# A change to a kernel

A Trainium2 kernel in raw Bass. Each change is traced through the code before it is run; then its result is given, and at the end why.

## The inputs

From the reference program:

~~~python
kernel_name = 'mk_lm_tower_d1_tok_ids1024_r4_67f6c7'
~~~

The reference program's inputs, by name, type and shape:

~~~text
x: int32 [64, 128]
L0_tok_domain_map: int32 [50257]
L0_tok_emb_table: float32 [50257, 256]
L0_tok_W_exp: float32 [8, 32, 256]
L0_tok_W_proj: float32 [8, 256, 32]
L0_attn_beta: float32 [16]
L0_attn_Wq: float32 [256, 256]
L0_attn_bq: float32 [256]
L0_attn_Wk: float32 [256, 256]
L0_attn_bk: float32 [256]
L0_attn_Wv: float32 [256, 256]
L0_attn_bv: float32 [256]
L0_attn_Wo: float32 [256, 256]
L0_attn_bo: float32 [256]
L0_ffn_Wg: float32 [256, 8]
L0_ffn_bg: float32 [8]
L0_ffn_We: float32 [256, 256]
L0_ffn_be: float32 [256]
~~~

## The kernel

This version passes the check below. Parts that the changes do not touch are left out, as marked.

~~~python
import concourse.bass as bass
from concourse import mybir
from contextlib import ExitStack
FP32 = mybir.dt.float32
BF16 = mybir.dt.bfloat16
INT32 = mybir.dt.int32
ALU = mybir.AluOpType
ACT = mybir.ActivationFunctionType
AX = mybir.AxisListType
SEQ, BATCH = 64, 128
DIM = 256
VOCAB = 50257
# ... lines 13 to 15 left out
N_EXP = 8
LN_EPS = 1e-5
TOKENS = SEQ * BATCH
TILE = 128
CHUNK = 2 * TILE
N_CHUNK = TOKENS // CHUNK
BLOCK = 32
BLOCKS = TILE // BLOCK
HALVES = DIM // 128
QUAD_HEADS = HEADS // 4
C_IDENT, C_MASK, C_SLOT, C_DOMAIN, C_END = 0, 128, 160, 164, 166
class Chunk:
    def __init__(self, offset, j=None):
# ... lines 29 to 37 stand in the diff
    for n in range(FIRST_STEP, LOOP_FROM):
        peeled(n)
    with engine.Fori(0, (LOOP_TO - LOOP_FROM) // 2) as j:
        for s in range(2):
            step(lambda lag: Chunk(LOOP_FROM + s + lag, j))
    for n in range(LOOP_TO, LAST_STEP + 1):
        peeled(n)
# ... lines 45 to 52 stand in the diff
    with ctx:
        def sb(name, shape, dt=FP32):
            return ctx.enter_context(nc.sbuf_tensor(name, shape, dt))
        def sem(name):
            return ctx.enter_context(nc.semaphore(name))
        const_sb = sb("const_sb", [128, C_END])
        ident = const_sb[:, C_IDENT:C_IDENT + 128]
        causal = const_sb[:, C_MASK:C_MASK + BLOCK]
        slot_mask = const_sb[:, C_SLOT:C_SLOT + 4]
# ... lines 62 to 64 left out
        w_exp_sb = sb("w_exp_sb", [128, HALVES, DIM])
        w_proj_sb = sb("w_proj_sb", [128, HALVES, DIM])
        wq_sb = sb("wq_sb", [128, HALVES, DIM])
        wk_sb = sb("wk_sb", [128, HALVES, DIM])
        wv_sb = sb("wv_sb", [128, HALVES, DIM])
        wo_sb = sb("wo_sb", [128, HALVES, DIM])
        wf_sb = sb("wf_sb", [128, HALVES, DIM + N_EXP])
        columns_sb = sb("columns_sb", [128, 4, HALVES])
        bq_sb, bk_sb, bv_sb, beta_sb = (columns_sb[:, n, :] for n in range(4))
        q_scale = sb("q_scale", [128, HALVES])
        q_bias = sb("q_bias", [128, HALVES])
        N_BIAS = 2 * DIM + N_EXP
        bias_row = sb("bias_row", [1, N_BIAS])
        bias_rest = sb("bias_rest", [1, N_BIAS])
        bias_rest2 = sb("bias_rest2", [1, N_BIAS])
        bias_parts = sb("bias_parts", [128, N_BIAS], BF16)
# ... lines 81 to 83 left out
        def pair(name, shape, dt=FP32):
            return [sb(f"{name}{p}", shape, dt) for p in range(2)]
        id_sb = pair("id_sb", [128, 2], INT32)
        dom_int = pair("dom_int", [128, 2], INT32)
        dom_bf = pair("dom_bf", [128, 2], BF16)
        base = pair("base", [128, 2, DIM])
        base_t = pair("base_t", [128, HALVES, CHUNK])
        dom_row = pair("dom_row", [128, CHUNK])
        expert_t = pair("expert_t", [128, HALVES, CHUNK])
        h1 = pair("h1", [128, 2, DIM])
        xn1 = pair("xn1", [128, 2, DIM])
        xn1_t = pair("xn1_t", [128, HALVES, CHUNK])
# ... lines 96 to 102 stand in the diff
        probs = pair("probs", [128, 16, BLOCK])
        probs_n = pair("probs_n", [128, 16, BLOCK])
        probs_t = [[sb(f"probs_t{p}{t}", [128, 16, BLOCK]) for t in range(2)] for p in range(2)]
        score_max = pair("score_max", [128, 16])
        prob_sum = pair("prob_sum", [128, 16])
        prob_inv = pair("prob_inv", [128, 16])
        ctx_t = pair("ctx_t", [128, HALVES, CHUNK])
        h2 = pair("h2", [128, 2, DIM])
        xn2 = pair("xn2", [128, 2, DIM])
        xn2_t = pair("xn2_t", [128, HALVES, CHUNK])
        out_sb = pair("out_sb", [128, 2, DIM])
        gate_max = pair("gate_max", [128, 2])
        gate_shift = pair("gate_shift", [128, 2, N_EXP])
        gate_exp = pair("gate_exp", [128, 2, N_EXP])
        gate_sum = pair("gate_sum", [128, 2])
        gate_best = pair("gate_best", [128, 2])
        ln = []
        for w in (1, 2):
            ln.append(dict(
                raw=pair(f"ln{w}_raw", [128, 2, 6]), stat=pair(f"ln{w}_stat", [128, 2, 2]),
                var=pair(f"ln{w}_var", [128, 2]), rstd=pair(f"ln{w}_rstd", [128, 2]),
                mr=pair(f"ln{w}_mr", [128, 2]), shift=pair(f"ln{w}_shift", [128, 2])))
# ... lines 125 to 139 stand in the diff
        s_passed = sem("passed")
        s_setup_v, s_setup_g, s_setup_a, s_setup_p = (sem(n) for n in ("setup_vector", "setup_pool", "setup_act",
                                                                       "setup_pe"))
# ... lines 143 to 149 stand in the diff
            sem(n) for n in ("base_turned", "dom_spread", "expert_done", "tok_done", "xn1_turned"))
        q_done, k_done, v_done, scores_done, ctx_done, attn_done, xn2_turned, ffn_done = (
            sem(n) for n in ("q_done", "k_done", "v_done", "scores_done", "ctx_done", "attn_done", "xn2_turned",
                             "ffn_done"))
        base_t_saved, dom_saved, xn1_saved, xn1_t_saved, k_saved, v_saved, exp_done, ctx_saved, xn2_saved, \
            xn2_t_saved, gate_exp_done = (
                sem(n) for n in ("base_t_saved", "dom_saved", "xn1_saved", "xn1_t_saved", "k_saved", "v_saved",
                                 "exp_done", "ctx_saved", "xn2_saved", "xn2_t_saved", "gate_exp_done"))
        expert_masked, h1_saved, q_saved, k_spread, scores_masked, max_done, sum_done, inv_done, probs_turned, \
            h2_saved, gate_max_done, gate_shifted, gate_sum_done, gate_ready, out_saved = (
                sem(n) for n in ("expert_masked", "h1_saved", "q_saved", "k_spread", "scores_masked", "max_done",
                                 "sum_done", "inv_done", "probs_turned", "h2_saved", "gate_max_done",
                                 "gate_shifted", "gate_sum_done", "gate_ready", "out_saved"))
        ln_raw = [sem(f"ln{w}_raw_done") for w in (1, 2)]
        ln_stat = [sem(f"ln{w}_stat_done") for w in (1, 2)]
        scores_shifted, probs_scaled = sem("scores_shifted"), sem("probs_scaled")
        ln_var = [sem(f"ln{w}_var_done") for w in (1, 2)]
        ln_rstd = [sem(f"ln{w}_rstd_done") for w in (1, 2)]
        ln_mr = [sem(f"ln{w}_mr_done") for w in (1, 2)]
        ln_shift = [sem(f"ln{w}_shift_done") for w in (1, 2)]
        def stand_alone(engine, c):
            if not isinstance(c.k, int):
                engine.sem_inc(s_passed, 1)
# ... lines 173 to 176 left out
        def _(sp):
            def load_ids(c):
                wait_past(sp, base_in[c.par], 32 * c.pair)
                wait_past(sp, dom_in[c.par], 32 * c.pair)
                stand_alone(sp, c)
                sp.dma_start(id_sb[c.par][:, :], ids_by_chunk[c.k]).then_inc(ids_in[c.par], 16)
            load_ids(Chunk(0))
            load_ids(Chunk(1))
            sp.dma_start(const_sb[:, :], consts).then_inc(s_consts, 16)
            sp.dma_start(columns_sb[:, :, :], columns).then_inc(s_columns, 16)
            sp.dma_start(w_exp_sb[:, :, :], w_exp.rearrange("(a p) m -> p a m", p=128)).then_inc(s_wexp, 16)
            sp.dma_start(w_proj_sb[:, :, :], w_proj.rearrange("(a p) m -> p a m", p=128)).then_inc(s_wproj, 16)
            for w, dst in ((wq, wq_sb), (wk, wk_sb), (wv, wv_sb)):
                sp.dma_start(dst[:, :, :], w.rearrange("(a p) m -> p a m", p=128)).then_inc(s_qkvw, 16)
            sp.dma_start(wo_sb[:, :, :], wo.rearrange("(a p) m -> p a m", p=128)).then_inc(s_wof, 16)
            sp.dma_start(wf_sb[:, :, 0:DIM], we.rearrange("(a p) m -> p a m", p=128)).then_inc(s_wof, 16)
# ... lines 193 to 217 stand in the diff
            run_steps(sp, step)
            for p in range(2):
                sp.wait_ge(out_stored[p], 16 * (N_CHUNK // 2))
        @block.gpsimd
        def _(pool):
            def gather(c):
                pool.wait_ge(ids_in[c.par], 16 * c.pair + 16)
                wait_past(pool, h1_saved, c.k - 1)
                wait_past(pool, dom_cast, c.k - 1)
                stand_alone(pool, c)
                for t in range(2):
                    pool.indirect_dma_start(base[c.par][:, t, :], None, emb_table,
                                            bass.IndirectOffsetOnAxis(id_sb[c.par][:, t:t + 1], 0))\
                        .then_inc(base_in[c.par], 16)
# ... lines 232 to 234 left out
            def cast_domains(c):
                pool.wait_ge(dom_in[c.par], 32 * c.pair + 32)
                wait_past(pool, dom_spread, c.k - 1)
                stand_alone(pool, c)
                pool.tensor_copy(dom_bf[c.par][:, :], dom_int[c.par][:, :]).then_inc(dom_cast, 1)
            def layernorm_scalars(w, c):
                L, p = ln[w], c.par
                pool.wait_ge(ln_stat[w], c.k + 1)
                wait_past(pool, xn1_saved if w == 0 else xn2_saved, c.k - 1)
                pool.tensor_tensor(L["var"][p][:, :], L["stat"][p][:, :, 1], eps[:, :], ALU.add)\
                    .then_inc(ln_var[w], 1)
                pool.wait_ge(ln_var[w], c.k + 1)
                pool.tensor_tensor(L["rstd"][p][:, :], L["var"][p][:, :], minus_half[:, :], ALU.pow)\
                    .then_inc(ln_rstd[w], 1)
                pool.wait_ge(ln_rstd[w], c.k + 1)
                pool.tensor_tensor(L["mr"][p][:, :], L["stat"][p][:, :, 0], L["rstd"][p][:, :], ALU.mult)\
                    .then_inc(ln_mr[w], 1)
                pool.wait_ge(ln_mr[w], c.k + 1)
                pool.tensor_tensor(L["shift"][p][:, :], L["mr"][p][:, :], minus_one[:, :], ALU.mult)\
                    .then_inc(ln_shift[w], 1)
            def shift_scores(c, t):
                pool.wait_ge(max_done, 2 * c.k + t + 1)
                wait_past(pool, exp_done, 2 * c.k + t - 1)
                pool.tensor_tensor(shifted[t][:, :, :], scores[t][:, :, :],
                                   score_max[t][:, :].unsqueeze(2).to_broadcast([128, 16, BLOCK]),
                                   ALU.subtract).then_inc(scores_shifted, 1)
            def scale_probs(c, t):
                pool.wait_ge(inv_done, 2 * c.k + t + 1)
                wait_past(pool, probs_turned, 2 * c.k + t - 1)
                pool.tensor_tensor(probs_n[t][:, :, :], probs[t][:, :, :],
                                   prob_inv[t][:, :].unsqueeze(2).to_broadcast([128, 16, BLOCK]),
                                   ALU.mult).then_inc(probs_scaled, 1)
            gather(Chunk(0))
            gather(Chunk(1))
            for tile, value in ((minus_half, -0.5), (minus_one, -1.0), (eps, LN_EPS)):
                pool.memset(tile[:, :], value).then_inc(s_setup_g, 1)
            for p in range(2):
                pool.memset(q_t[p][:, :, :, :], 0.0).then_inc(s_setup_g, 1)
            for p in range(2):
# ... lines 274 to 292 stand in the diff
        @block.scalar
        def _(act):
            act.wait_ge(s_columns, 16)
            act.activation(q_scale[:, :], beta_sb[:, :], ACT.Exp, scale=-1.0).then_inc(s_setup_a, 1)
            def save_base_t(c):
                act.wait_ge(base_turned, c.k + 1)
                wait_past(act, expert_done, c.k - 1)
                act.activation(base_t[c.par][:, :, :], ps_base_t, ACT.Copy).then_inc(base_t_saved, 1)
                act.wait_ge(dom_spread, c.k + 1)
                wait_past(act, expert_masked, c.k - 1)
                act.activation(dom_row[c.par][:, :], ps_dom, ACT.Copy).then_inc(dom_saved, 1)
            def normalise(w, c, src, dst, saved, turned):
                L, p = ln[w], c.par
                act.wait_ge(ln_shift[w], c.k + 1)
                wait_past(act, turned, c.k - 1)
                for t in range(2):
                    last = act.activation(dst[p][:, t, :], src[p][:, t, :], ACT.Identity,
                                          scale=L["rstd"][p][:, t:t + 1], bias=L["shift"][p][:, t:t + 1])
                last.then_inc(saved, 1)
            def save_k(c):
                act.wait_ge(k_done, c.k + 1)
                wait_past(act, k_spread, c.k - 1)
                for a in range(HALVES):
                    last = act.activation(k_t[c.par][:, a, :], ps_k[:, a, :], ACT.Identity,
                                          bias=bk_sb[:, a:a + 1])
                last.then_inc(k_saved, 1)
            def exponentials(c, t):
# ... lines 320 to 358 stand in the diff
            dve.wait_ge(s_consts, 16)
            dve.tensor_copy(ident_bf[:, :], ident)
            dve.memset(ones_bf[:, :], 1.0)
            dve.memset(bias_parts[:, :], 0.0).then_inc(s_setup_v, 1)
            dve.wait_ge(s_setup_a, 1)
            dve.tensor_scalar(q_scale[:, :], q_scale[:, :], float(D_HEAD) ** -0.5, None, ALU.mult)\
               .then_inc(s_setup_v, 1)
            dve.wait_ge(s_setup_v, 2)
            dve.tensor_tensor(q_bias[:, :], bq_sb[:, :], q_scale[:, :], ALU.mult).then_inc(s_setup_v, 1)
            dve.wait_ge(s_setup_v, 3)
# ... lines 369 to 375 stand in the diff
                dve.wait_ge(s_setup_v, 5)
                dve.tensor_tensor(bias_rest[0:1, :], bias_row[0:1, :], bias_parts[0:1, :], ALU.subtract)\
                   .then_inc(s_setup_v, 1)
                dve.wait_ge(s_setup_v, 6)
                dve.tensor_copy(bias_parts[32:33, :], bias_rest[0:1, :])
                dve.tensor_copy(bias_row[0:1, :].bitcast(BF16)[:, 0:N_BIAS], bias_rest[0:1, :])\
                   .then_inc(s_setup_v, 1)
                dve.wait_ge(s_setup_v, 7)
                dve.tensor_tensor(bias_rest2[0:1, :], bias_rest[0:1, :],
                                  bias_row[0:1, :].bitcast(BF16)[:, 0:N_BIAS], ALU.subtract)\
                   .then_inc(s_setup_v, 1)
                dve.wait_ge(s_setup_v, 8)
                dve.tensor_copy(bias_parts[64:65, :], bias_rest2[0:1, :]).then_inc(s_setup_v, 1)
            def statistics(w, c, src):
                L, p = ln[w], c.par
                wait_past(dve, ln_shift[w], c.k - 1)
                for t in range(2):
                    last = dve.bn_stats(L["raw"][p][:, t, :], src[p][:, t, :])
                last.then_inc(ln_raw[w], 1)
                dve.wait_ge(ln_raw[w], c.k + 1)
                stand_alone(dve, c)
                for t in range(2):
                    last = dve.bn_aggr(L["stat"][p][:, t, :], L["raw"][p][:, t, :])
                last.then_inc(ln_stat[w], 1)
            def sums(c, t):
                dve.wait_ge(exp_done, 2 * c.k + t + 1)
                wait_past(dve, probs_scaled, 2 * c.k + t - 1)
                dve.tensor_reduce(prob_sum[t][:, :], probs[t][:, :, :], AX.X, ALU.add).then_inc(sum_done, 1)
                dve.wait_ge(sum_done, 2 * c.k + t + 1)
                dve.reciprocal(prob_inv[t][:, :], prob_sum[t][:, :]).then_inc(inv_done, 1)
            def turn_probs(c, t):
                dve.wait_ge(probs_scaled, 2 * c.k + t + 1)
                wait_past(dve, ctx_done, c.k - 1)
                dve.transpose(probs_t[c.par][t][:, :, :], probs_n[t][:, :, :]).then_inc(probs_turned, 1)
            def mask_scores(c, t):
                dve.wait_ge(scores_done, 2 * c.k + t + 1)
                wait_past(dve, scores_shifted, 2 * c.k + t - 1)
                dve.tensor_tensor(scores[t][:, :, :], ps_scores[t],
                                  causal.unsqueeze(1).to_broadcast([128, 16, BLOCK]), ALU.add)\
                   .then_inc(scores_masked, 1)
                dve.wait_ge(scores_masked, 2 * c.k + t + 1)
                dve.tensor_reduce(score_max[t][:, :], scores[t][:, :, :], AX.X, ALU.max).then_inc(max_done, 1)
# ... lines 418 to 424 stand in the diff
                    wait_past(dve, tok_done, c.k - 1)
                    for a in range(HALVES):
                        last = dve.scalar_tensor_tensor(expert_t[c.par][:, a, :], dom_row[c.par][:, :],
# ... lines 428 to 434 stand in the diff
                       .then_inc(gate_max_done, 1)
                    dve.wait_ge(gate_max_done, c.k + 1)
# ... lines 437 to 446 stand in the diff
                       .then_inc(gate_sum_done, 1)
                    dve.wait_ge(gate_sum_done, c.k + 1)
                    dve.reciprocal(gate_best[c.par][:, :], gate_sum[c.par][:, :]).then_inc(gate_ready, 1)
                    dve.wait_ge(gate_ready, c.k + 1)
                    wait_past(dve, out_stored[c.par], 16 * c.pair)
                    for t in range(2):
# ... lines 453 to 459 stand in the diff
                        dve.wait_ge(s_setup_g, 7)
                    for a in range(HALVES):
                        for s in range(2):
                            rows = slice(64 * s, 64 * s + 64)
                            last = dve.tensor_scalar(q_t[c.par][rows, a, s, :], ps_q[rows, a, :],
                                                     q_scale[rows, a:a + 1], q_bias[rows, a:a + 1],
                                                     ALU.mult, ALU.add)
                    last.then_inc(q_saved, 1)
                    dve.wait_ge(k_saved, c.k + 1)
                    for i in range(4):
# ... lines 470 to 497 stand in the diff
        @block.tensor
        def _(pe):
            def turn(src, dst, sem_done):
                for a in range(HALVES):
                    for t in range(2):
                        last = pe.transpose(dst[:, a, t * TILE:(t + 1) * TILE],
                                            src[:, t, a * 128:(a + 1) * 128], ident)
                last.then_inc(sem_done, 1)
            def features_out(dst, weight, src_t, sem_done):
                for m in range(HALVES):
                    for a in range(HALVES):
                        last = pe.matmul(dst[:, m, :], weight[:, a, m * 128:(m + 1) * 128], src_t[:, a, :],
                                         start=(a == 0), stop=(a == HALVES - 1))
                last.then_inc(sem_done, 1)
            def tokens_out(dst, src_t, weight, sem_done, bias=None):
                for t in range(2):
                    for a in range(HALVES):
                        last = pe.matmul(dst[:, t, :], src_t[:, a, t * TILE:(t + 1) * TILE], weight[:, a, :],
                                         start=(a == 0), stop=(a == HALVES - 1 and bias is None))
                    if bias is not None:
                        last = pe.matmul(dst[:, t, :], ones_bf[:, :], bias, start=False, stop=True)
                last.then_inc(sem_done, 1)
            def bring_in(c):
                if isinstance(c.k, int) and c.k == 0:
# ... lines 522 to 561 stand in the diff
                                last = pe.matmul(
                                    ps_ctx[64 * (i % 2):64 * (i % 2) + 64, i // 2,
                                           t * TILE + b * BLOCK:t * TILE + (b + 1) * BLOCK],
# ... lines 565 to 593 stand in the diff
                            for u in range(4):
                                last = pe.matmul(ps_scores[t][32 * u:32 * u + 32, 4 * b:4 * b + 4, :],
# ... lines 596 to 614 stand in the diff
    c = np.zeros((128, C_END), np.float32)
    p = np.arange(128)
    c[:, C_IDENT:C_IDENT + 128] = np.eye(128)
    query, key = (p % BLOCK)[:, None], np.arange(BLOCK)[None, :]
    seen = (query // 16 == key // 16) & (key <= query)
    c[:, C_MASK:C_MASK + BLOCK] = np.where(seen, 0.0, -1e30)
    c[:, C_SLOT:C_SLOT + 4] = (p // D_HEAD % 4)[:, None] == np.arange(4)[None, :]
    c[:, C_DOMAIN:C_DOMAIN + 2] = (p[:, None] + 128 * np.arange(2)[None, :]) // EXPAND
    return c
def kernel(**inputs):
# ... lines 625 to 628 left out
    order = a["x"].reshape(SEQ // DILATION, DILATION, BATCH).transpose(2, 1, 0).reshape(N_CHUNK, 2, 128)
    in_ctx_order = a["L0_attn_Wo"].T.reshape(4, 4, D_HEAD, DIM).transpose(1, 0, 2, 3).reshape(DIM, DIM)
    bv_in_ctx_order = a["L0_attn_bv"].reshape(4, 4, D_HEAD).transpose(1, 0, 2).reshape(DIM)
    wv_in_quad_order = a["L0_attn_Wv"].T.reshape(DIM, 4, 4, D_HEAD).transpose(0, 1, 3, 2).reshape(DIM, DIM)
    per_feature = [a["L0_attn_bq"], a["L0_attn_bk"], bv_in_ctx_order, np.repeat(a["L0_attn_beta"], D_HEAD)]
    arrays = {
        "ids": order.transpose(0, 2, 1).reshape(N_CHUNK * 128, 2),
        "domain_map": a["L0_tok_domain_map"].reshape(VOCAB, 1),
        "emb_table": a["L0_tok_emb_table"],
        "w_exp": a["L0_tok_W_exp"].reshape(DIM, DIM).T,
        "w_proj": a["L0_tok_W_proj"].transpose(0, 2, 1).reshape(DIM, DIM),
        "wq": a["L0_attn_Wq"].T, "wk": a["L0_attn_Wk"].T, "wv": wv_in_quad_order, "wo": in_ctx_order,
        "columns": np.stack([x.reshape(HALVES, 128).T for x in per_feature], 1),
# ... lines 642 to 649 left out
    out = nc.dram_tensor("out", (TOKENS, DIM), FP32, kind="ExternalOutput").ap()
# ... lines 651 to 653 left out
    return got.reshape(BATCH, DILATION, SEQ // DILATION, DIM).transpose(2, 1, 0, 3).reshape(SEQ, BATCH, DIM)
~~~

## The check

Each version is built for the chip and then run in the instruction-level simulator with its race detector on. The run must end, and the outputs must be finite and agree with the reference within bounds. A version can fail by a data race, a semaphore race, a deadlock, NaN or inf, wrong values, a read of memory that it has not written, or a refusal by the build. The simulator fills memory that was never written with NaN and refuses most reads of bytes that still belong to an earlier tile. The race detector takes semaphore waits and drains, with what follows from them, as order. Queue order serves between TensorE's matmuls and transposes, except in the row-tile case below; on another engine it does not order a compute instruction's write after an earlier compute instruction's read, whatever the distance. It also counts as data races, when nothing orders them, two engines on one PSUM bank and 32-partition quadrant, reads included; two matmuls from different row tiles of one tiling mode into one bank and quadrant; and two Pool instructions in which different Q7 cores both read or both write the same 16 partitions, the cores being counted from each operand's start partition. A wait on an engine's compute instruction covers its earlier compute instructions. Most reads of SBUF or PSUM bytes last written under another tensor's name are refused, padding included.

## Change 1, to the kernel above

~~~diff
--- before.py
+++ after.py
@@ -29,9 +29,9 @@
         self.par = offset % 2
         self.k = offset if j is None else 2 * j + offset
         self.pair = offset // 2 if j is None else j + offset // 2
-LEAD_IN, ENTER, QKV, CTX, FFN, OUT = 1, 0, -1, -2, -3, -4
+LEAD_IN, ENTER, CTX, TURN, FFN = 1, 0, -1, -2, -3
 LOOP_FROM, LOOP_TO = 6, 30
-FIRST_STEP, LAST_STEP = -1, N_CHUNK - 1 - OUT
+FIRST_STEP, LAST_STEP = -1, N_CHUNK - 1 - FFN
 def run_steps(engine, step):
     def peeled(n):
         step(lambda lag: Chunk(n + lag) if 0 <= n + lag < N_CHUNK else None)
@@ -45,8 +45,8 @@
 def wait_past(engine, sem, count):
     if not isinstance(count, int) or count > 0:
         engine.wait_ge(sem, count)
-def at_most_all(count):
-    return min(count, N_CHUNK) if isinstance(count, int) else count
+def at_most_all(count, per_chunk=1):
+    return min(count, per_chunk * N_CHUNK) if isinstance(count, int) else count
 def build_lm_tower(nc, ids, domain_map, emb_table, w_exp, w_proj, wq, wk, wv, wo, bo, wg, bg, we, be,
                    columns, consts, out):
     ctx = ExitStack()
@@ -96,7 +96,6 @@
         q_t = pair("q_t", [128, HALVES, 2, CHUNK])
         k_t = pair("k_t", [128, HALVES, CHUNK])
         k_slots = pair("k_slots", [128, HALVES, 4, CHUNK])
-        v_sb = pair("v_sb", [128, 2, DIM])
         v_diag = pair("v_diag", [128, 2, BLOCKS, DIM])
         scores = pair("scores", [128, 16, BLOCK])
         shifted = pair("shifted", [128, 16, BLOCK])
@@ -125,15 +124,14 @@
         ps = ctx.enter_context(nc.psum_tensor("ps", [128, 8, 512], FP32))
         def halves(bank):
             return ps[:, bank, :].rearrange("p (a n) -> p a n", a=2)
-        ps_xn1_t, ps_attn = halves(0), halves(0)
-        ps_expert, ps_xn2_t = halves(1), halves(1)
-        ps_q, ps_k = halves(2), halves(3)
-        ps_scores = [ps[:, 2 + t, :].rearrange("p (m t) -> p m t", t=BLOCK) for t in range(2)]
-        ps_ctx, ps_base_t = halves(4), halves(4)
-        ps_ffn = ps[:, 5:7, 0:DIM + N_EXP]
-        ps_tok = halves(6)
-        ps_v = halves(7)
-        ps_dom = ps[:, 7, 0:CHUNK]
+        ps_expert, ps_xn1_t = halves(0), halves(0)
+        ps_base_t, ps_attn = halves(1), halves(1)
+        ps_dom, ps_v = ps[:, 2, 0:CHUNK], halves(2)
+        ps_tok, ps_q = halves(3), halves(3)
+        ps_ffn = ps[:, 4:6, 0:DIM + N_EXP]
+        ps_scores = [ps[:, 4 + t, :].rearrange("p (m t) -> p m t", t=BLOCK) for t in range(2)]
+        ps_ctx = halves(6)
+        ps_xn2_t, ps_k = halves(7), halves(7)
         s_consts, s_wexp, s_wproj, s_qkvw, s_wof, s_rows, s_columns = (
             sem(n) for n in ("consts_in", "wexp_in", "wproj_in", "qkv_weights_in", "wo_wffn_in", "bias_rows_in",
                              "columns_in"))
@@ -143,7 +141,6 @@
         ids_in = [sem(f"ids_in{p}") for p in range(2)]
         base_in = [sem(f"base_in{p}") for p in range(2)]
         dom_in = [sem(f"dom_in{p}") for p in range(2)]
-        v_moved = [sem(f"v_moved{p}") for p in range(2)]
         out_stored = [sem(f"out_stored{p}") for p in range(2)]
         dom_cast = sem("dom_cast")
         base_turned, dom_spread, expert_done, tok_done, xn1_turned = (
@@ -193,25 +190,11 @@
             sp.dma_start(wf_sb[:, :, DIM:], wg.rearrange("(a p) m -> p a m", p=128)).then_inc(s_wof, 16)
             for b, at, n in ((bo, 0, DIM), (be, DIM, DIM), (bg, 2 * DIM, N_EXP)):
                 sp.dma_start(bias_row[0:1, at:at + n], b.rearrange("(a n) -> a n", a=1)).then_inc(s_rows, 16)
-            def move_v(c):
-                sp.wait_ge(v_saved, c.k + 1)
-                stand_alone(sp, c)
-                wait_past(sp, ctx_done, c.k - 1)
-                if isinstance(c.k, int) and c.k < 2:
-                    sp.wait_ge(s_setup_g, 7)
-                stand_alone(sp, c)
-                for b in range(BLOCKS):
-                    for u in range(4):
-                        sp.dma_start(v_diag[c.par][32 * u:32 * u + 32, :, b, 64 * u:64 * u + 64],
-                                     v_sb[c.par][32 * b:32 * b + 32, :, 64 * u:64 * u + 64])\
-                          .then_inc(v_moved[c.par], 16)
             def step(chunk_of):
                 if (c := chunk_of(ENTER + 2)) is not None:
                     if not (isinstance(c.k, int) and c.k < 2):
                         load_ids(c)
-                if (c := chunk_of(QKV)) is not None:
-                    move_v(c)
-                if (c := chunk_of(OUT)) is not None:
+                if (c := chunk_of(FFN)) is not None:
                     sp.wait_ge(out_saved, 2 * c.k + 2)
                     stand_alone(sp, c)
                     sp.dma_start(out_by_chunk[c.k], out_sb[c.par][:, :, :]).then_inc(out_stored[c.par], 16)
@@ -274,19 +257,19 @@
                 pool.memset(v_diag[p][:, :, :, :], 0.0).then_inc(s_setup_g, 1)
             pool.wait_ge(s_setup_g, 7)
             def step(chunk_of):
+                if (c := chunk_of(LEAD_IN)) is not None:
+                    cast_domains(c)
                 if (c := chunk_of(CTX)) is not None:
                     scale_probs(c, 0)
                     scale_probs(c, 1)
+                if (c := chunk_of(ENTER)) is not None:
+                    layernorm_scalars(0, c)
                 if (c := chunk_of(ENTER + 2)) is not None:
                     if not (isinstance(c.k, int) and c.k < 2):
                         gather(c)
                 if (c := chunk_of(CTX)) is not None:
                     layernorm_scalars(1, c)
                 if (c := chunk_of(ENTER)) is not None:
-                    layernorm_scalars(0, c)
-                if (c := chunk_of(LEAD_IN)) is not None:
-                    cast_domains(c)
-                if (c := chunk_of(QKV)) is not None:
                     shift_scores(c, 0)
                     shift_scores(c, 1)
             run_steps(pool, step)
@@ -320,39 +303,44 @@
                 act.wait_ge(scores_shifted, 2 * c.k + t + 1)
                 wait_past(act, probs_scaled, 2 * c.k + t - 1)
                 act.activation(probs[t][:, :, :], shifted[t][:, :, :], ACT.Exp).then_inc(exp_done, 1)
+            def save_v_diagonal(c):
+                act.wait_ge(v_done, c.k + 1)
+                wait_past(act, ctx_done, c.k - 1)
+                if isinstance(c.k, int) and c.k < 2:
+                    act.wait_ge(s_setup_g, 7)
+                for b in range(BLOCKS):
+                    for u in range(4):
+                        last = act.activation(v_diag[c.par][32 * u:32 * u + 32, :, b, 64 * u:64 * u + 64],
+                                              ps_v[32 * b:32 * b + 32, :, 64 * u:64 * u + 64], ACT.Copy)
+                last.then_inc(v_saved, 1)
             def step(chunk_of):
-                if (c := chunk_of(QKV)) is not None:
-                    act.wait_ge(xn1_turned, c.k + 1)
-                    wait_past(act, v_done, c.k - 1)
-                    act.activation(xn1_t[c.par][:, :, :], ps_xn1_t, ACT.Copy).then_inc(xn1_t_saved, 1)
-                if (c := chunk_of(OUT)) is not None:
+                if (c := chunk_of(CTX)) is not None:
+                    exponentials(c, 0)
+                    exponentials(c, 1)
+                if (c := chunk_of(LEAD_IN)) is not None:
+                    save_base_t(c)
+                if (c := chunk_of(FFN)) is not None:
                     act.wait_ge(gate_shifted, c.k + 1)
                     wait_past(act, gate_sum_done, c.k - 1)
                     act.activation(gate_exp[c.par][:, :, :], gate_shift[c.par][:, :, :], ACT.Exp)\
                        .then_inc(gate_exp_done, 1)
-                if (c := chunk_of(QKV)) is not None:
-                    save_k(c)
                 if (c := chunk_of(CTX)) is not None:
                     act.wait_ge(ctx_done, c.k + 1)
                     wait_past(act, attn_done, c.k - 1)
                     act.activation(ctx_t[c.par][:, :, :], ps_ctx, ACT.Copy).then_inc(ctx_saved, 1)
-                if (c := chunk_of(QKV)) is not None:
-                    act.wait_ge(v_done, c.k + 1)
-                    wait_past(act, v_moved[c.par], 256 * c.pair)
-                    act.activation(v_sb[c.par][:, :, :], ps_v, ACT.Copy).then_inc(v_saved, 1)
-                if (c := chunk_of(CTX)) is not None:
-                    normalise(1, c, h2, xn2, xn2_saved, xn2_turned)
-                if (c := chunk_of(FFN)) is not None:
+                if (c := chunk_of(TURN)) is not None:
                     act.wait_ge(xn2_turned, c.k + 1)
                     wait_past(act, ffn_done, c.k - 1)
                     act.activation(xn2_t[c.par][:, :, :], ps_xn2_t, ACT.Copy).then_inc(xn2_t_saved, 1)
                 if (c := chunk_of(ENTER)) is not None:
                     normalise(0, c, h1, xn1, xn1_saved, xn1_turned)
-                if (c := chunk_of(LEAD_IN)) is not None:
-                    save_base_t(c)
-                if (c := chunk_of(QKV)) is not None:
-                    exponentials(c, 0)
-                    exponentials(c, 1)
+                    act.wait_ge(xn1_turned, c.k + 1)
+                    wait_past(act, v_done, c.k - 1)
+                    act.activation(xn1_t[c.par][:, :, :], ps_xn1_t, ACT.Copy).then_inc(xn1_t_saved, 1)
+                    save_k(c)
+                    save_v_diagonal(c)
+                if (c := chunk_of(CTX)) is not None:
+                    normalise(1, c, h2, xn2, xn2_saved, xn2_turned)
             run_steps(act, step)
         @block.vector
         def _(dve):
@@ -369,7 +357,7 @@
             def split_biases():
                 dve.wait_ge(s_setup_p, 1)
                 dve.wait_ge(s_rows, 16 * 3)
-                dve.tensor_tensor(bias_row[0:1, 0:DIM], ps[0:1, 5, 0:DIM], bias_row[0:1, 0:DIM], ALU.add)\
+                dve.tensor_tensor(bias_row[0:1, 0:DIM], ps[0:1, 7, 0:DIM], bias_row[0:1, 0:DIM], ALU.add)\
                    .then_inc(s_setup_v, 1)
                 dve.wait_ge(s_setup_v, 4)
                 dve.tensor_copy(bias_parts[0:1, :], bias_row[0:1, :]).then_inc(s_setup_v, 1)
@@ -418,7 +406,6 @@
             def step(chunk_of):
                 if (c := chunk_of(CTX)) is not None:
                     sums(c, 0)
-                    sums(c, 1)
                 if (c := chunk_of(ENTER)) is not None:
                     dve.wait_ge(expert_done, c.k + 1)
                     dve.wait_ge(dom_saved, c.k + 1)
@@ -428,7 +415,24 @@
                                                         row_domain[:, a:a + 1], ps_expert[:, a, :],
                                                         ALU.is_equal, ALU.mult)
                     last.then_inc(expert_masked, 1)
-                if (c := chunk_of(OUT)) is not None:
+                if (c := chunk_of(CTX)) is not None:
+                    sums(c, 1)
+                    turn_probs(c, 0)
+                if (c := chunk_of(ENTER)) is not None:
+                    dve.wait_ge(tok_done, c.k + 1)
+                    dve.wait_ge(base_in[c.par], 32 * c.pair + 32)
+                    wait_past(dve, ln_raw[0], c.k - 1)
+                    wait_past(dve, xn1_saved, c.k - 1)
+                    wait_past(dve, h2_saved, c.k - 1)
+                    dve.scalar_tensor_tensor(h1[c.par][:, :, :], ps_tok, 0.1, base[c.par][:, :, :],
+                                             ALU.mult, ALU.add).then_inc(h1_saved, 1)
+                    dve.wait_ge(h1_saved, c.k + 1)
+                    statistics(0, c, h1)
+                    if isinstance(c.k, int) and c.k == 0:
+                        split_biases()
+                if (c := chunk_of(CTX)) is not None:
+                    turn_probs(c, 1)
+                if (c := chunk_of(FFN)) is not None:
                     dve.wait_ge(ffn_done, c.k + 1)
                     wait_past(dve, gate_exp_done, c.k - 1)
                     dve.tensor_reduce(gate_max[c.par][:, :], ps_ffn[:, :, DIM:], AX.X, ALU.max)\
@@ -437,10 +441,7 @@
                     dve.tensor_tensor(gate_shift[c.par][:, :, :], ps_ffn[:, :, DIM:],
                                       gate_max[c.par][:, :].unsqueeze(2).to_broadcast([128, 2, N_EXP]),
                                       ALU.subtract).then_inc(gate_shifted, 1)
-                if (c := chunk_of(CTX)) is not None:
-                    turn_probs(c, 0)
-                    turn_probs(c, 1)
-                if (c := chunk_of(OUT)) is not None:
+                if (c := chunk_of(FFN)) is not None:
                     dve.wait_ge(gate_exp_done, c.k + 1)
                     wait_past(dve, out_saved, 2 * c.k - 2)
                     dve.tensor_reduce(gate_sum[c.par][:, :], gate_exp[c.par][:, :, :], AX.X, ALU.add)\
@@ -453,7 +454,16 @@
                         dve.scalar_tensor_tensor(out_sb[c.par][:, t, :], ps_ffn[:, t, 0:DIM],
                                                  gate_best[c.par][:, t:t + 1], h2[c.par][:, t, :],
                                                  ALU.mult, ALU.add).then_inc(out_saved, 1)
-                if (c := chunk_of(QKV)) is not None:
+                if (c := chunk_of(CTX)) is not None:
+                    dve.wait_ge(attn_done, c.k + 1)
+                    wait_past(dve, ln_raw[1], c.k - 1)
+                    wait_past(dve, xn2_saved, c.k - 1)
+                    wait_past(dve, out_saved, 2 * c.k - 2)
+                    dve.tensor_tensor(h2[c.par][:, :, :], ps_attn, h1[c.par][:, :, :], ALU.add)\
+                       .then_inc(h2_saved, 1)
+                    dve.wait_ge(h2_saved, c.k + 1)
+                    statistics(1, c, h2)
+                if (c := chunk_of(ENTER)) is not None:
                     dve.wait_ge(q_done, c.k + 1)
                     wait_past(dve, scores_done, 2 * c.k - 2)
                     if isinstance(c.k, int) and c.k < 2:
@@ -470,28 +480,7 @@
                         last = dve.tensor_scalar(k_slots[c.par][:, :, i, :], k_t[c.par][:, :, :],
                                                  slot_mask[:, i:i + 1], None, ALU.mult)
                     last.then_inc(k_spread, 1)
-                if (c := chunk_of(CTX)) is not None:
-                    dve.wait_ge(attn_done, c.k + 1)
-                    wait_past(dve, ln_raw[1], c.k - 1)
-                    wait_past(dve, xn2_saved, c.k - 1)
-                    wait_past(dve, out_saved, 2 * c.k - 2)
-                    dve.tensor_tensor(h2[c.par][:, :, :], ps_attn, h1[c.par][:, :, :], ALU.add)\
-                       .then_inc(h2_saved, 1)
-                    dve.wait_ge(h2_saved, c.k + 1)
-                    statistics(1, c, h2)
-                if (c := chunk_of(ENTER)) is not None:
-                    dve.wait_ge(tok_done, c.k + 1)
-                    dve.wait_ge(base_in[c.par], 32 * c.pair + 32)
-                    wait_past(dve, ln_raw[0], c.k - 1)
-                    wait_past(dve, xn1_saved, c.k - 1)
-                    wait_past(dve, h2_saved, c.k - 1)
-                    dve.scalar_tensor_tensor(h1[c.par][:, :, :], ps_tok, 0.1, base[c.par][:, :, :],
-                                             ALU.mult, ALU.add).then_inc(h1_saved, 1)
-                    dve.wait_ge(h1_saved, c.k + 1)
-                    statistics(0, c, h1)
-                    if isinstance(c.k, int) and c.k == 0:
-                        split_biases()
-                if (c := chunk_of(QKV)) is not None:
+                if (c := chunk_of(ENTER)) is not None:
                     mask_scores(c, 0)
                     mask_scores(c, 1)
             run_steps(dve, step)
@@ -522,40 +511,44 @@
                     pe.wait_ge(s_consts, 16)
                     pe.wait_ge(s_setup_v, 1)
                 pe.wait_ge(base_in[c.par], 32 * c.pair + 32)
-                wait_past(pe, ctx_saved, c.k - 2)
-                wait_past(pe, base_t_saved, c.k)
+                wait_past(pe, h2_saved, c.k - 2)
                 turn(base[c.par], ps_base_t, base_turned)
                 pe.wait_ge(dom_cast, c.k + 1)
                 wait_past(pe, v_saved, c.k - 1)
-                wait_past(pe, dom_saved, c.k)
                 for t in range(2):
                     last = pe.matmul(ps_dom[:, t * TILE:(t + 1) * TILE],
                                      dom_bf[c.par][:, t:t + 1].to_broadcast([128, 128]), ident_bf[:, :],
                                      start=True, stop=True)
                 last.then_inc(dom_spread, 1)
             def step(chunk_of):
-                if (c := chunk_of(QKV)) is not None:
-                    pe.wait_ge(xn1_saved, c.k + 1)
-                    wait_past(pe, h2_saved, c.k - 1)
-                    turn(xn1[c.par], ps_xn1_t, xn1_turned)
                 if (c := chunk_of(ENTER)) is not None:
                     if isinstance(c.k, int) and c.k == 0:
                         pe.wait_ge(s_wexp, 16)
                     pe.wait_ge(base_t_saved, c.k + 1)
-                    wait_past(pe, expert_masked, c.k)
-                    wait_past(pe, xn2_t_saved, c.k - 3)
+                    wait_past(pe, xn1_t_saved, c.k)
                     features_out(ps_expert, w_exp_sb, base_t[c.par], expert_done)
-                if (c := chunk_of(QKV)) is not None:
+                if (c := chunk_of(LEAD_IN)) is not None:
+                    bring_in(c)
                     if isinstance(c.k, int) and c.k == 0:
-                        pe.wait_ge(s_qkvw, 16 * 3)
-                    pe.wait_ge(xn1_t_saved, c.k + 1)
-                    wait_past(pe, scores_masked, 2 * c.k)
-                    features_out(ps_q, wq_sb, xn1_t[c.par], q_done)
-                    features_out(ps_k, wk_sb, xn1_t[c.par], k_done)
-                if (c := chunk_of(CTX)) is not None:
-                    pe.wait_ge(v_moved[c.par], 256 * c.pair + 256)
+                        pe.wait_ge(s_wof, 16 * 3)
+                        for a in range(HALVES):
+                            last = pe.matmul(ps[0:1, 7, 0:DIM], bv_sb[:, a:a + 1], wo_sb[:, a, :],
+                                             start=(a == 0), stop=(a == HALVES - 1))
+                        last.then_inc(s_setup_p, 1)
+                if (c := chunk_of(ENTER)) is not None:
+                    if isinstance(c.k, int) and c.k == 0:
+                        pe.wait_ge(s_wproj, 16)
+                    pe.wait_ge(expert_masked, c.k + 1)
+                    wait_past(pe, q_saved, c.k)
+                    tokens_out(ps_tok, expert_t[c.par], w_proj_sb, tok_done)
+                if (c := chunk_of(FFN)) is not None:
+                    pe.wait_ge(xn2_t_saved, c.k + 1)
+                    pe.wait_ge(scores_masked, at_most_all(2 * c.k + 6, 2))
+                    tokens_out(ps_ffn, xn2_t[c.par], wf_sb, ffn_done, bias_parts[:, DIM:])
+                if (c := chunk_of(CTX)) is not None:
+                    pe.wait_ge(v_saved, c.k + 1)
                     pe.wait_ge(probs_turned, 2 * c.k + 2)
-                    pe.wait_ge(base_t_saved, at_most_all(c.k + 3))
+                    wait_past(pe, ctx_saved, c.k)
                     for t in range(2):
                         for b in range(BLOCKS):
                             for i in range(4):
@@ -565,29 +558,36 @@
                                     v_diag[c.par][:, t, b, i::4],
                                     probs_t[c.par][t][:, 4 * b + i, :], start=True, stop=True)
                     last.then_inc(ctx_done, 1)
-                if (c := chunk_of(QKV)) is not None:
-                    pe.wait_ge(dom_saved, at_most_all(c.k + 2))
-                    tokens_out(ps_v, xn1_t[c.par], wv_sb, v_done)
+                if (c := chunk_of(TURN)) is not None:
+                    pe.wait_ge(xn2_saved, c.k + 1)
+                    pe.wait_ge(k_saved, at_most_all(c.k + 2))
+                    turn(xn2[c.par], ps_xn2_t, xn2_turned)
+                if (c := chunk_of(ENTER)) is not None:
+                    pe.wait_ge(xn1_saved, c.k + 1)
+                    pe.wait_ge(expert_masked, c.k + 1)
+                    turn(xn1[c.par], ps_xn1_t, xn1_turned)
                 if (c := chunk_of(CTX)) is not None:
                     pe.wait_ge(ctx_saved, c.k + 1)
                     if isinstance(c.k, int) and c.k == 0:
                         pe.wait_ge(s_setup_v, 9)
-                    pe.wait_ge(xn1_t_saved, at_most_all(c.k + 2))
+                    pe.wait_ge(base_t_saved, at_most_all(c.k + 3))
                     tokens_out(ps_attn, ctx_t[c.par], wo_sb, attn_done, bias_parts[:, 0:DIM])
                 if (c := chunk_of(ENTER)) is not None:
                     if isinstance(c.k, int) and c.k == 0:
-                        pe.wait_ge(s_wproj, 16)
-                    pe.wait_ge(expert_masked, c.k + 1)
-                    wait_past(pe, h1_saved, c.k)
-                    wait_past(pe, out_saved, 2 * (c.k - 3))
-                    tokens_out(ps_tok, expert_t[c.par], w_proj_sb, tok_done)
-                if (c := chunk_of(FFN)) is not None:
-                    pe.wait_ge(xn2_saved, c.k + 1)
-                    pe.wait_ge(expert_masked, at_most_all(c.k + 4))
-                    turn(xn2[c.par], ps_xn2_t, xn2_turned)
-                if (c := chunk_of(QKV)) is not None:
+                        pe.wait_ge(s_qkvw, 16 * 3)
+                        pe.wait_ge(s_setup_v, 4)
+                    pe.wait_ge(xn1_t_saved, c.k + 1)
+                    pe.wait_ge(h1_saved, c.k + 1)
+                    wait_past(pe, xn2_t_saved, c.k - 1)
+                    features_out(ps_q, wq_sb, xn1_t[c.par], q_done)
+                    features_out(ps_k, wk_sb, xn1_t[c.par], k_done)
+                if (c := chunk_of(ENTER)) is not None:
+                    pe.wait_ge(dom_saved, at_most_all(c.k + 2))
+                    tokens_out(ps_v, xn1_t[c.par], wv_sb, v_done)
+                if (c := chunk_of(ENTER)) is not None:
                     pe.wait_ge(q_saved, c.k + 1)
                     pe.wait_ge(k_spread, c.k + 1)
+                    wait_past(pe, out_saved, 2 * c.k - 4)
                     for t in range(2):
                         for b in range(BLOCKS):
                             cols = slice(t * TILE + b * BLOCK, t * TILE + (b + 1) * BLOCK)
@@ -596,19 +596,6 @@
                                                  q_t[c.par][:, u // 2, u % 2, cols],
                                                  k_slots[c.par][:, u // 2, :, cols], start=True, stop=True)
                         last.then_inc(scores_done, 1)
-                if (c := chunk_of(LEAD_IN)) is not None:
-                    bring_in(c)
-                    if isinstance(c.k, int) and c.k == 0:
-                        pe.wait_ge(s_wof, 16 * 3)
-                        for a in range(HALVES):
-                            last = pe.matmul(ps[0:1, 5, 0:DIM], bv_sb[:, a:a + 1], wo_sb[:, a, :],
-                                             start=(a == 0), stop=(a == HALVES - 1))
-                        last.then_inc(s_setup_p, 1)
-                if (c := chunk_of(FFN)) is not None:
-                    pe.wait_ge(xn2_t_saved, c.k + 1)
-                    wait_past(pe, out_saved, 2 * c.k)
-                    pe.wait_ge(h1_saved, at_most_all(c.k + 4))
-                    tokens_out(ps_ffn, xn2_t[c.par], wf_sb, ffn_done, bias_parts[:, DIM:])
             run_steps(pe, step)
 def lay_out_constants():
     import numpy as np
~~~

### Trace

1. The diff, hunk by hunk.
- Stages become LEAD_IN 1, ENTER 0, CTX -1, TURN -2, FFN -3; LAST_STEP becomes 34 with 32 chunks.
- `at_most_all` gains `per_chunk`.
- `v_sb`, `v_moved` and `move_v` go.
- The PSUM map is redrawn: bank 0 expert/xn1_t, 1 base_t/attn, 2 dom/v, 3 tok/q, 4-5 ffn/scores, 6 ctx, 7 xn2_t/k.
- SP stores at FFN.
- Pool order: cast first, then scale_probs, LN 0, gather, LN 1, shift_scores.
- ACT gains `save_v_diagonal` and a new order.
- DVE gets a new order; the bias product is read from bank 7.
- PE gets a new order; many waits are dropped or changed, among them `wait_past(pe, dom_saved, c.k)` and `wait_past(pe, out_saved, 2 * c.k)`.

2. `save_v_diagonal` reads `ps_v[32 * b:32 * b + 32, :, 64u..]` and writes `v_diag[32 * u:32 * u + 32, :, b, 64u..]`. Each side has shape 32x2x64, partition starts are multiples of 32, and ACT may read PSUM. Does it meet the memset of v_diag? For chunks 0 and 1 it waits `s_setup_g` 7, and reuse waits `ctx_done` c.k-1, which covers chunk c-2 of the same parity. PE then waits `v_saved` c.k+1. This closes.

3. Can one step n block? The PE order is expert(n), bring_in(n+1), tok(n), ffn(n-3), ctx(n-1), turn xn2(n-2), turn xn1(n), attn(n-1), q/k(n), v(n), scores(n).
- DVE sums(n-1) need exponentials, which stand first on ACT and need shift_scores(n-1) from Pool's step n-1.
- tok needs expert_masked. ctx needs both turn_probs, which precede the gate work on DVE.
- ACT's gate Exp needs gate_shifted from ffn(n-3), issued before ctx. ACT's ctx copy precedes the xn2_t copy and normalise 0, as PE issues them.
- attn precedes q on PE, and h2 precedes the q save on DVE.
- Pool's LN 1 follows h2, and shift_scores follows mask_scores.

No cycle appears. In step 0, `s_setup_v` 4 before q comes from split_biases, which follows statistics(0) and needs `s_setup_p` from step -1. That closes too.

4. Banks 0, 1, 3, 6 and 7, middle trip n=10.
- Bank 0: expert(10) waits xn1_t_saved 10, and xn1 turn(10) waits expert_masked 11.
- Bank 1: attn(9) waits base_t_saved 12. bring_in(11) waits h2_saved 9, thus h2 of chunk 8, whose attn ran in step 9.
- Bank 3: tok(10) waits q_saved 10, and q(10) waits h1_saved 11.
- Bank 6: ctx(9) waits ctx_saved 9.
- Bank 7: turn(8) waits k_saved 10, and k(10) waits xn2_t_saved 9. The bias product's read is the fourth `s_setup_v` increment, awaited before the first k.

These close.

5. Bank 2, middle trip: bring_in(11) waits v_saved 10, the read of v(9). Before issuing v(9), PE waited dom_saved 11, the read of dom(10). So v's waits stand in for the deleted `dom_saved` wait.

6. Does that stand-in hold at the first trips? Step -1 runs bring_in(0), which writes `ps_dom` in bank 2 and increments `dom_spread` to 1. ACT then runs save_base_t(0): `act.activation(base_t...).then_inc(base_t_saved, 1)`, then a wait on dom_spread 1, then `act.activation(dom_row[c.par][:, :], ps_dom, ACT.Copy).then_inc(dom_saved, 1)`.

In step 0 PE runs expert(0) after base_t_saved 1, then bring_in(1). There `wait_past(pe, v_saved, c.k - 1)` has count 0, and `wait_past` emits nothing unless `count > 0`. The h2_saved count is -1 and is skipped too. What remains is base_in[1] at 32 and dom_cast 2, after which the `ps_dom` matmuls overwrite all 256 columns.

7. Does another wait bring dom_saved 1 in? By then PE has waited s_consts, s_setup_v 1, base_in[0], dom_cast 1, s_wof, s_wexp, base_t_saved 1, base_in[1] and dom_cast 2.
- base_t_saved 1 is attached to the ACT instruction before the dom copy, so it does not cover that later copy.
- dom_cast 2 comes from `cast_domains` of chunk 1, whose `wait_past(pool, dom_spread, c.k - 1)` is count 0. Pool has waited only on gathers, ids and its own setup; the cast now stands first in its step.
- base_in[1] comes from a gather issued at the start.
- DVE's expert mask waits dom_saved 1, but PE first hears of it through expert_masked before tok(0), after bring_in(1).

So ACT's read of chunk 0's dom and PE's write of chunk 1's dom touch one bank, the same bytes, with no order between them. The Trainium skill's PSUM page states that a TensorE write and a ScalarE read on one bank and quadrant collide, and that hardware does not arbitrate. That probably short ACT copy may finish in time, but timing is not order for the detector.

8. Banks 4-5, middle: ffn(7) in step 10 waits scores_masked 20, and scores(10) wait out_saved 16, the reads of chunk 7. This closes while scores run.

At the tail, steps 32 to 34 have no ENTER. Step 32 issues ffn(29); step 33 issues ffn(30) into the same `ps_ffn`. Its waits are xn2_t_saved 31 and scores_masked min(66, 64)=64. xn2_t(30) is saved by ACT in step 32 after gate Exp(29), which needs gate_shifted 30 and gate_sum_done 28, both before out(29) on DVE; ctx_done 32 needs turn_probs(31), before out(29) on DVE. Nothing covers `scalar_tensor_tensor(out_sb..., ps_ffn[:, t, 0:DIM], ...)` of chunk 29. The deleted out_saved wait would have done so. This is a second unordered pair. ffn(31) against out(30) is alike: xn2_saved 32 follows h2(31), which precedes out(30) on DVE.

9. v(31) over v(30), with no bring_in(32): ctx(30) in step 31 waits v_saved 31. This closes.

10. Weighing: no deadlock and no illegal operand was found. The first fault met is in step 0, dom(1) written over dom(0) in bank 2 without order after ACT's read. The ffn tail pairs repeat the kind of fault. The forecast is a data race, a PSUM bank conflict.

Verdict before the run: it fails with a data race (chance of passing: 4 in 100).

### Result

The version failed with a data race.

~~~text
PsumBankConflict: PSUM bank conflict (core 0): Activation READ(ps) and the earlier PE WRITE(ps) both use PSUM bank 2, partitions 0-31, and nothing orders them: the earlier instruction is PE instruction #18 and engine Activation is only synchronized with PE instructions through #6.
Prior Instruction I-2176 :  PE Matmult out=[dt.float32@ps_set+1152:[[4096, 128], [1, 128]]] in=[dt.bfloat16@ident_bf_set:[[128, 128], [1, 128]], dt.bfloat16@dom_bf1_set+1:[[2, 128], [0, 128]]] start_tensor_calc=True stop_tensor_calc=True tile_size=(128, 128) tile_position=(0, 0)  update:S[dom_spread]++1
Current Instruction I-708 : ACT Activation wait:S[dom_spread]>=1 out=[dt.float32@dom_row0_set:[[256, 128], [1, 256]]] in=[dt.float32@ps_set+1024:[[4096, 128], [1, 256]], 0, 1, 0] func=ActivationFunctionType.Copy  update:S[dom_saved]++1
~~~

## Trying a fix

Steps 6 and 7 found it. PE #18, I-2176, writes chunk 1's `dom_bf1` product at `ps+1152`; I-708 reads chunk 0 from `ps+1024` into `dom_row0`, synchronized only through #6. Restore the `dom_saved` wait; step 8's tail needs the `out_saved` wait before `ffn` too.

~~~diff
--- before.py
+++ after.py
@@ -516,4 +516,5 @@
                 pe.wait_ge(dom_cast, c.k + 1)
                 wait_past(pe, v_saved, c.k - 1)
+                wait_past(pe, dom_saved, c.k)
                 for t in range(2):
                     last = pe.matmul(ps_dom[:, t * TILE:(t + 1) * TILE],
@@ -545,4 +546,5 @@
                     pe.wait_ge(xn2_t_saved, c.k + 1)
                     pe.wait_ge(scores_masked, at_most_all(2 * c.k + 6, 2))
+                    wait_past(pe, out_saved, 2 * c.k)
                     tokens_out(ps_ffn, xn2_t[c.par], wf_sb, ffn_done, bias_parts[:, DIM:])
                 if (c := chunk_of(CTX)) is not None:
~~~

`dom_saved` 1 now precedes dom(1); ACT reaches it after `dom_spread` 1, so nothing circular arises. At the tail, ffn(30) waits `out_saved` 60 and ffn(31) waits 62, both supplied by the step before. Later increments need the matmuls behind these waits, so the counts stay exact. The other banks close at both ends when recounted. The remaining risk is a hidden SBUF hazard or a build limit on waits. Chance of passing: 88 in 100.

The patched version passed the check.

The run confirms that the version with both waits passes the check; it was not run on a chip. The patch cures the race. From chunk 2 on and before the tail, the two waits ask for order that other waits already give, so the overlap given up is that of the unordered pairs. No run had only the first wait restored, so the need for the `out_saved` wait rests on step 8. The printed lines show no further place to mend.

## Why change 1 failed

The rule is that two engines on one PSUM bank and quadrant need an order from waits or drains. The Trainium skill's PSUM page says hardware does not arbitrate such an overlap, raises an error and mostly returns wrong data to the reader. A chip is therefore exposed too, and even without overlap the copy could take chunk 1's domains (not run). Before the change, `wait_past(pe, dom_saved, c.k)` protected the copy.

The trace in hindsight. The forecast was right. Steps 6 and 7 decided it, and for the simulated run the result settles step 7's doubt about timing: the PE write is listed as the earlier instruction.

Step 8's second fault was not reached by the failing run. Recounted, ffn(30) in step 33 needs `out_saved` 60 and had no wait that gives it, so it stands on the code. The patched version waits for that count.

To carry over. When a deleted PSUM reuse wait is meant to be replaced by a chain through another buffer in the same bank, evaluate that chain for the first chunks, where `wait_past` drops non-positive counts, and for the last steps, where the intervening stage no longer runs.
